# A change to a kernel

A Trainium2 kernel in raw Bass. Each change is traced through the code before it is run; then its result is given, and at the end why.

## The inputs

From the reference program:

~~~python
kernel_name = 'mk_macaron_d1_jaxref_r8_57b42b'
~~~

The reference program's inputs, by name, type and shape:

~~~text
L0_attn_x: float32 [32, 256, 128]
L0_attn_W_qk: float32 [128, 256]
L0_attn_b_qk: float32 [256]
L0_attn_W_v: float32 [128, 256]
L0_attn_b_v: float32 [256]
L0_attn_W_g: float32 [128, 256]
L0_attn_b_g: float32 [256]
L0_attn_W_o: float32 [256, 128]
L0_attn_b_o: float32 [128]
L0_ffn_Wfc_s: float32 [128, 512]
L0_ffn_bfc_s: float32 [512]
L0_ffn_Wproj_s: float32 [512, 128]
L0_ffn_bproj_s: float32 [128]
L0_ffn_Wr: float32 [128, 8]
L0_ffn_Wfc: float32 [8, 128, 512]
L0_ffn_bfc: float32 [8, 512]
L0_ffn_Wproj: float32 [8, 512, 128]
L0_ffn_bproj: float32 [8, 128]
~~~

## The kernel

This version passes the check below. Parts that the changes do not touch are left out, as marked.

~~~python
import math
from contextlib import ExitStack
import numpy as np
import concourse.bass as bass
from concourse import mybir
F32 = mybir.dt.float32
F32R = mybir.dt.float32r
U32 = mybir.dt.uint32
I32 = mybir.dt.int32
ALU = mybir.AluOpType
ACT = mybir.ActivationFunctionType
AX = mybir.AxisListType
ds = bass.ds
P = 128
SEQ = 256
TB = SEQ // P
HEADS, KD, VD = 16, 8, 16
VB = HEADS * VD
HID = 512
NE = 8
EX = NE + 1
JOB = 512
SUB = JOB // P
CH = HID // P
TOKENS = 32 * SEQ
SEQS = TOKENS // SEQ
BLOCKS = TOKENS // P
HALF = BLOCKS // 2
TILES = TOKENS // JOB
GRAIN = JOB // 2
MOST = TOKENS // 2 // GRAIN
PAIR_JOBS = NE // 2
HALF_JOBS = -(-(TOKENS // GRAIN + NE - 1) // 2)
ENTRIES = HALF_JOBS + PAIR_JOBS
JOBS = 2 * HALF_JOBS
LN_EPS = 1e-5
RMS_EPS = float(np.finfo(np.float32).eps)
DENOM_LO, DENOM_HI = 1.0, 50000.0
UP_RING, G_RING = 3, 8
PAIRS = HEADS // 2
QUADS, A_RING = HEADS // 4, 2
ROUTE, PLACE = 12, 42
HALF_TILES = TILES // 2
UP_SETS, STAGES = 3, 3
TURN_AT, SPLIT_AT = (3, 1), 4
COUNT_AT, PLACE_AT = (14, 5), (16, 7)
ROUTING_STEPS = ({12: 7, 13: 6, 15: 1, 17: 12, 18: 12, 19: 12}, {3: 5, 4: 8, 6: 1, 8: 18, 9: 18})
SHARED_FIRST = (TILES, 8)
BESIDE = (HALF_TILES, TILES - 2)
RESTORED = (14, 15, 8, 9, 10, 11, 12, 13)
LATE_SEQS, LATE_BY = 28, 4
LATE_COUNT, LATE_PLACE, LATE_SCATTER = 21, 22, 24
LATE_EACH = 4
LATE_FIRST = LATE_EACH * (SEQS - LATE_SCATTER)
LATE_STEPS = {**{(20, p): 2 for p in range(6)}, (20, 6): 1, (21, 6): 1, (22, 2): 1, (22, 6): 2, (22, 7): 4, (23, 0): 4, (23, 1): 4,
              (23, 2): 4, (23, 3): 3, (23, 4): 3, (23, 5): 2, (23, 6): 2, (23, 7): 3}
CAUSAL = 3 * P
ROW = 2 * HID
UP_ROW, UP_STRIDE = ROW + CH, ROW + 16
C_ID, C_BEFORE, C_IOTA = 0, P, 2 * P
C_LOWER = C_IOTA + NE
C_FULL = C_LOWER + NE * NE
C_EVEN = C_FULL + MOST
C_ENTRY = C_EVEN + PAIR_JOBS
C_END = C_ENTRY + 2 * ENTRIES
def job_order():
    shared = [("shared", t) for t in range(TILES)]
    pairs, whole = ([[("routed", HALF_JOBS * half + k) for k in ks] for half in range(2)]
                    for ks in (range(PAIR_JOBS), range(PAIR_JOBS, HALF_JOBS)))
# ... lines 70 to 75 left out
    for layer in range(2):
# ... lines 77 to 90 left out
def set_users(jobs):
    return {s: (job, i) for job in jobs for i, s in enumerate(job["sets"])}
def down_schedule(jobs):
    users, slots, last = set_users(jobs), {}, -1
    for s, (job, i) in sorted(users.items()):
        free = users[s - 2][0]["n"] + 2 if s >= 2 else 0
        at = min(max(job["n"], free, last + (i > 0)), job["n"] + 1)
        assert at >= free
        slots.setdefault(at, []).append(s)
        last = at
    return slots
def ffn_programs(nc, m):
    keep, pb, sem = m["keep"], m["bank"], m["sem"]
    stats = [keep(f"stats{i}", [P, SUB, 6]) for i in range(2)]
    mv = [keep(f"mv{i}", [P, SUB, 2]) for i in range(2)]
    veps, rstd = keep("veps", [P, SUB]), [keep(f"rstd{i}", [P, SUB]) for i in range(2)]
    shifted = [keep(f"shifted{i}", [P, SUB]) for i in range(2)]
    logits = keep("logits", [P, HALF, NE])
    gap, egap1 = keep("gap", [P, BLOCKS]), keep("egap1", [P, BLOCKS])
# ... lines 110 to 136 left out
    before = const[:, C_BEFORE:C_BEFORE + P]
    def xn_rows(n):
        return (m["xn_early"] if n < HALF else xn_late)[:, n % HALF, :]
    def up_parts(s):
        return w_up[s % UP_SETS][:, 0:HID], w_up[s % UP_SETS][:, HID:ROW]
# ... lines 142 to 163 left out
    cleared, stored, preset = [sem(f"cleared{i}") for i in range(2)], sem("stored"), sem("preset")
    shift_done = sem("shift_done")
    stats_step, var_eps, rstd_done, xn_done = sem("stats_step"), sem("var_eps"), sem("rstd_done"), sem("xn_done")
    xn_turned, xf_done, logits_done = sem("xn_turned"), sem("xf_done"), sem("logits_done")
    route, gap_done, egap_done, gate_step = sem("route"), sem("gap_done"), sem("egap_done"), sem("gate_step")
# ... lines 169 to 180 left out
    STATS = 2 * SUB
    counted_here = {"updates": 0, "combined": 0}
    def rows_of(dram, job):
        at = SUB * (job["k"] % HALF_JOBS)
        return dram[job["half"]][:, at:at + SUB, :]
    def nth_beside(layer, t):
        return t if layer == 0 else TILES + t - BESIDE[1]
    def wait_for_rows(engine, layer, t):
        if layer == 0:
            engine.wait_ge(xn_done, SUB * (t + 1))
        elif t < HALF_TILES:
            engine.wait_ge(late_xn, SUB * (t + 1))
        else:
            engine.wait_ge(xn_done, SUB * (TILES + RESTORED.index(t) + 1))
    def banks_of(q):
        return banks[q == 2]
    def up_weights_at(s):
        return 16 * (s // UP_SETS + 1)
    def gathers(layer, half):
        first = BLOCKS * (2 * layer + half)
        return range(first, first + BLOCKS)
    def block_and_choice(k):
        return k // BLOCKS % 2 * HALF + k % BLOCKS // 2, k % 2
    def sync_const(sp):
        sp.dma_start(const[:], m["const_dram"]).then_inc(loaded_const, 16)
# ... lines 206 to 229 left out
    def sync_save(sp, e):
        sp.wait_ge(w_lo_done, e + 1)
        sp.dma_start(m["up_rows"][:, e, 0:ROW], up_out[e % 2][:].rearrange("p i n -> p (i n)").bitcast(F32)).then_inc(up_saved[e % 2], 16)
    def sync_weights(sp, e):
        if e >= STAGES:
            sp.wait_ge(w_lo_done, e - STAGES + 1)
        up, down = m["w_dram"][e]
        sp.dma_start(stage[e % STAGES][:, 0:HID], up).then_inc(loaded_w[e % STAGES], 16)
        sp.dma_start(stage[e % STAGES][:, HID:].rearrange("p (c n) -> p c n", c=CH), down).then_inc(loaded_w[e % STAGES], 16)
    def sync_clear(sp, half):
        if half == 0:
            sp.wait_ge(preset, 2)
        for t in range(HALF_JOBS):
            sp.dma_start(m["x_slots"][half][:, SUB * t:SUB * (t + 1), :], y_rows[:]).then_inc(cleared[half], 16)
    def load_job(sp, job):
        ordinal = job["ordinal"]
        if ordinal >= 2:
            sp.wait_ge(x_turned, routed_jobs[ordinal - 2]["n"] + 1)
        sp.wait_ge(scattered[job["half"]], 16 * BLOCKS * (job["layer"] + 1))
        sp.dma_start(xj[ordinal % 2][:], rows_of(m["x_slots"], job)).then_inc(x_loaded[ordinal % 2], 16)
    def place_up(sp, job):
        sp.wait_ge(table_done, 2 * job["layer"] + job["half"] + 1)
        for at, s in enumerate(job["sets"]):
            e = sp.value_load(table[0:1, job["entry"] + at:job["entry"] + at + 1], min_val=1, max_val=NE)
            if s >= UP_SETS:
                sp.wait_ge(gelu_done, CH * (users[s - UP_SETS][0]["n"] + 1))
            sp.dma_start(w_up[s % UP_SETS][:].bitcast(F32), m["up_rows"][:, ds(e, 1), 0:UP_ROW].squeeze(1)).then_inc(up_ready[s % UP_SETS], 16)
    def sync_jobs(sp, layer):
        for job in of_layer[layer]:
            if job["routed"] and job["k"] % HALF_JOBS == 0:
                place_up(sp, job)
                load_job(sp, job)
            elif job["routed"]:
                load_job(sp, job)
                place_up(sp, job)
    def sync_store(sp, half):
        for t in range(half * TILES // 2, (half + 1) * TILES // 2):
            sp.wait_ge(combined, gathers(1, half)[0] + 2 * SUB * (t - half * TILES // 2 + 1))
            sp.wait_ge(x_updated, TILES + t + 1)
            sp.dma_start(m["out_dram"][:, SUB * t:SUB * (t + 1), :], x[:, SUB * t:SUB * (t + 1), :]).then_inc(stored, 16)
    def sync_end(sp):
        sp.wait_ge(stored, 16 * TILES)
        for half in range(2):
            sp.wait_ge(cleared[half], 16 * HALF_JOBS)
        sp.wait_ge(y_stored, 16 * 2 * JOBS)
    def turn_rows(pe, layer, t):
        at = nth_beside(layer, t)
        wait_for_rows(pe, layer, t)
        in_head = t < HALF_TILES
# ... lines 279 to 287 left out
    def score_rows(pe, layer, t):
        pe.wait_ge(xf_done, nth_beside(layer, t) + 1)
        if layer == 0 and t == HALF_TILES:
            pe.wait_ge(route, ROUTE + 3)
        for j in range(SUB):
            cols = slice((SUB * (t % HALF_TILES) + j) * NE, (SUB * (t % HALF_TILES) + j + 1) * NE)
            last = pe.matmul(logits_ps[:, cols], xf[t % 2 if t < HALF_TILES else 1][:, j * P:(j + 1) * P], wr[:], start=True, stop=True)
        last.then_inc(logits_done, 1)
    def count_rows(pe, q):
        pe.wait_ge(loaded_const, 16)
        pe.wait_ge(route, PLACE * q + ROUTE)
        for e in range(NE):
            last = pe.matmul(banks_of(q)["counts"][:, e:e + 1], chosen[:, e, :], ones[:, 0:1], start=True, stop=True)
        last.then_inc(counted, 1)
    def total_rows(pe, q):
        pe.wait_ge(route, PLACE * q + ROUTE + 2)
        pe.matmul(banks_of(q)["total"], ones[0:BLOCKS, :], counts[0:BLOCKS, :], start=True, stop=True).then_inc(totalled, 1)
    def place_rows(pe, q):
        position = banks_of(q)["position"]
        pe.wait_ge(route, PLACE * q + ROUTE + 2)
        pe.matmul(position, before, chosen.rearrange("p e c -> p (e c)"), start=True, stop=False)
        pe.matmul(position, ones[0:BLOCKS, :], ahead.rearrange("p e c -> p (e c)"), start=False, stop=True).then_inc(placed, 1)
    def tensor_route(pe):
        pe.wait_ge(loaded_small, 48)
        for t in range(HALF_TILES):
            turn_rows(pe, 0, t)
            if t:
                score_rows(pe, 0, t - 1)
        score_rows(pe, 0, HALF_TILES - 1)
        count_rows(pe, 0)
        total_rows(pe, 0)
        place_rows(pe, 0)
    def tensor_between(pe, layer, i):
        t = BESIDE[layer] + i - TURN_AT[layer]
        if BESIDE[layer] <= t - 1 < TILES:
            score_rows(pe, layer, t - 1)
        if BESIDE[layer] <= t < TILES:
            turn_rows(pe, layer, t)
        if i == COUNT_AT[layer]:
            count_rows(pe, 2 * layer + 1)
        if i == PLACE_AT[layer]:
            total_rows(pe, 2 * layer + 1)
            place_rows(pe, 2 * layer + 1)
    def late_seq(b):
        return b - LATE_BY if 0 <= b - LATE_BY < LATE_SEQS else None
    def late_rows(s, j):
        return xn_rows(TB * s + j) if s < SEQS // 2 else ring[:, TB * (s % 2) + j, :]
    def late_turn(pe, b):
        s = late_seq(b)
        if s is None:
            return
        pe.wait_ge(late_xn, TB * (s + 1))
        for j in range(TB):
            last = pe.transpose(late_ps[:, j * P:(j + 1) * P], late_rows(s, j), ident)
        last.then_inc(late_turned, 1)
# ... lines 343 to 354 left out
    def late_place(pe, b):
        place_rows(pe, 2)
    def late_cleared(pe, b):
        if late_seq(b) is not None:
            pe.wait_ge(late_taken, late_seq(b) + 1)
        if b == LATE_COUNT:
            pe.wait_ge(route, PLACE * 2 + ROUTE + 2)
        if b == LATE_PLACE:
            pe.wait_ge(route, PLACE * 2 + ROUTE + 3)
    def late_placed(pe, b):
        if b == LATE_PLACE:
            pe.wait_ge(position_taken, 1)
    def shares(job):
        return [slice(i * GRAIN, (i + 1) * GRAIN) for i in range(2)] if job["pair"] else [slice(0, JOB)]
    def tensor_jobs(pe, layer):
        def turn(job):
            if job["routed"]:
                pe.wait_ge(x_loaded[job["ordinal"] % 2], 16 * (job["ordinal"] // 2 + 1))
            else:
                wait_for_rows(pe, layer, job["k"])
            for j in range(SUB):
                rows = xj[job["ordinal"] % 2][:, j, :] if job["routed"] else xn_rows(SUB * job["k"] + j)
                last = pe.transpose(t_ps[:, j * P:(j + 1) * P], rows, ident)
            last.then_inc(x_turned, 1)
# ... lines 379 to 414 left out
        def back(job):
            pe.wait_ge(y_taken, job["n"] + 1)
            if not job["first"]:
                earlier = jobs[job["n"] - 1]
                pe.wait_ge(rows_done if earlier["routed"] else x_updated, earlier["ordinal"] + 1)
            for j in range(SUB):
                last = pe.transpose(b_ps[:, j * P:(j + 1) * P], y_sb[:, j * P:(j + 1) * P], ident)
            last.then_inc(y_turned, 1)
# ... lines 423 to 425 left out
        else:
            pe.wait_ge(m["ret_updated"], SEQS)
        turn(mine[0])
        for i, job in enumerate(mine):
# ... lines 430 to 440 left out
    def take_turned(act, layer, t):
        at = nth_beside(layer, t)
        act.wait_ge(xn_turned, at + 1)
        in_head = t < HALF_TILES
        back = 2 if in_head else 1
        if at >= back:
            act.wait_ge(logits_done, at - back + 1)
        act.activation(xf[t % 2 if in_head else 1][:], t_ps if in_head and t % 2 == 0 else turn_ps, ACT.Copy).then_inc(xf_done, 1)
    def round_weights(act, e):
        act.wait_ge(loaded_w[e % STAGES], 32 * (e // STAGES + 1))
        if e > 2:
            act.wait_ge(up_saved[e % 2], 16 * ((e - 1) // 2))
        act.activation((up_out[e % 2] if e else up_shared)[:, 0, :], stage[e % STAGES][:, 0:HID], ACT.Copy)
        act.activation(down_hi[:, e, :], stage[e % STAGES][:, HID:], ACT.Copy).then_inc(w_hi_done, 1)
    def scalar_route(act):
        act.wait_ge(loaded_small, 48)
        for t in range(HALF_TILES):
            take_turned(act, 0, t)
            if t == 3:
                round_weights(act, 0)
    def late_take(act, b):
        s = late_seq(b)
        if s is None:
            return
        act.wait_ge(late_turned, s + 1)
        if s:
            act.wait_ge(late_scored, s)
        act.activation(xf_late[:], late_ps[:, 0:TB * P], ACT.Copy).then_inc(late_xf, 1)
    def restore_rows(act, t):
        act.wait_ge(shift_late, 1)
        for j in range(SUB):
            n = SUB * t + j
            act.activation(xn_rows(n), x[:, n, :], ACT.Identity, bias=shifted_late[:, n - HALF:n - HALF + 1],
                           scale=rstd_late[:, n:n + 1]).then_inc(xn_done, 1)
    def scalar_between(act, layer, i):
        t = RESTORED[i] if layer == 1 and i < len(RESTORED) else BESIDE[0] + i - 2 if layer == 0 else TILES
        if layer == 1 and HALF_TILES <= t < BESIDE[1]:
            restore_rows(act, t)
        elif BESIDE[layer] <= t < TILES:
            act.wait_ge(shift_done, HALF_TILES + t - BESIDE[1] + 1 if layer else t - HALF_TILES + 1)
            for j in range(SUB):
                act.activation(xn_rows(SUB * t + j), x[:, SUB * t + j, :], ACT.Identity, bias=shifted[t % 2][:, j:j + 1],
                               scale=rstd[t % 2][:, j:j + 1]).then_inc(xn_done, 1)
        t = BESIDE[layer] + i - TURN_AT[layer] - 1
        if BESIDE[layer] <= t < TILES:
            take_turned(act, layer, t)
        if layer == 0 and 1 <= i - SPLIT_AT < EX:
            round_weights(act, i - SPLIT_AT)
    def scalar_jobs(act, layer):
        def take_x(job):
            n = job["n"]
            act.wait_ge(x_turned, n + 1)
            if n:
                act.wait_ge(up_done, CH * n)
            act.activation(x_hi[:], t_ps, ACT.Copy).then_inc(x_hi_done, 1)
# ... lines 496 to 522 left out
        def take_y(job):
            n = job["n"]
            act.wait_ge(down_half, 2 * n + 2)
            if job["routed"]:
                act.wait_ge(down_ready, job["sets"][-1] + 1)
            if not job["first"]:
                act.wait_ge(y_turned, n)
            bias = [bias_down[s % 2][:] for s in job["sets"]] or [biases[:, 0, CH:CH + 1]]
            for cols, added in zip(shares(job), bias):
                last = act.activation(y_sb[:, cols], y_ps[:, cols], ACT.Identity, bias=added)
            last.then_inc(y_taken, 1)
        def take_rows(job):
            act.wait_ge(y_turned, job["n"] + 1)
            if job["ordinal"]:
                act.wait_ge(y_stored, 16 * job["ordinal"])
            else:
                for half in range(2):
                    act.wait_ge(cleared[half], 16 * HALF_JOBS)
            act.activation(y_rows[:].rearrange("p j c -> p (j c)"), b_ps, ACT.Copy).then_inc(rows_done, 1)
            act.wait_ge(rows_done, job["ordinal"] + 1)
            act.dma_start(rows_of(m["y_slots"], job), y_rows[:]).then_inc(y_stored, 16)
        mine = of_layer[layer]
        take_x(mine[0])
        for i, job in enumerate(mine):
            if i >= 2:
                take_y(mine[i - 2])
            hidden(job)
            if i + 1 < len(mine):
                take_x(mine[i + 1])
            if i >= 2 and mine[i - 2]["routed"]:
                take_rows(mine[i - 2])
            scalar_between(act, layer, i)
        take_y(mine[-2])
        for s in down_slots.get(mine[-1]["n"] + 1, ()):
            if users[s][0]["layer"] == layer:
                place_down(s)
        if mine[-2]["routed"]:
            take_rows(mine[-2])
        take_y(mine[-1])
        if mine[-1]["routed"]:
            take_rows(mine[-1])
    def vector_preset(dve):
        dve.memset(half_neg[:], -0.5)
        dve.memset(eps[:], LN_EPS)
        dve.memset(euler[:], float(np.e))
        dve.memset(y_rows[:], 0.0).then_inc(preset, 2)
        dve.wait_ge(loaded_small, 48)
    chosen = big[:, 0:JOB].rearrange("p (e c) -> p e c", e=NE)
    ahead = big[0:BLOCKS, JOB:2 * JOB].rearrange("p (e c) -> p e c", e=NE)
    def row_stats(dve, layer, t):
        at = nth_beside(layer, t)
        if layer == 0:
            dve.wait_ge(loaded_x[0 if t < 2 else 1 if t < HALF_TILES else 2], 16)
        if at >= 2:
            dve.wait_ge(rstd_done, at - 1)
        for j in range(SUB):
            dve.bn_stats(stats[t % 2][:, j, :], x[:, SUB * t + j, :]).then_inc(stats_step, 1)
        dve.wait_ge(stats_step, STATS * at + SUB)
        for j in range(SUB):
            dve.bn_aggr(mv[t % 2][:, j, :], stats[t % 2][:, j, :]).then_inc(stats_step, 1)
    def split_weights(dve, e):
        dve.wait_ge(w_hi_done, e + 1)
        up = up_out[e % 2] if e else up_shared
        dve.tensor_tensor(up[:, 1, :], stage[e % STAGES][:, 0:HID], up[:, 0, :].bitcast(F32), ALU.subtract)
        dve.tensor_tensor(down_lo[:, e, :], stage[e % STAGES][:, HID:], down_hi[:, e, :].bitcast(F32), ALU.subtract).then_inc(w_lo_done, 1)
    def vector_between(dve, layer, i, routing):
        t = BESIDE[layer] + i + layer
        if t < TILES:
            row_stats(dve, layer, t)
        t = BESIDE[layer] + i - (1 - layer)
        if BESIDE[layer] <= t < TILES:
            dve.wait_ge(rstd_done, nth_beside(layer, t) + 1)
            if t >= BESIDE[layer] + 2:
                dve.wait_ge(xn_done, SUB * (t - 1))
            dve.scalar_tensor_tensor(shifted[t % 2][:], mv[t % 2][:, :, 0], -1.0, rstd[t % 2][:], ALU.mult, ALU.mult)\
               .then_inc(shift_done, 1)
        if layer == 0 and 2 <= i - SPLIT_AT < EX + 1:
            split_weights(dve, i - SPLIT_AT - 1)
        for _ in range(ROUTING_STEPS[layer].get(i, 0)):
            next(routing, None)
    def choose_and_place(dve, q):
        layer, half = q // 2, q % 2
        base = PLACE * q
        equal, key = (big[:, 2 * JOB + i * HALF * NE:2 * JOB + (i + 1) * HALF * NE].rearrange("p (n e) -> p n e", e=NE) for i in range(2))
        slot_part = big[:, 2 * JOB:3 * JOB].rearrange("p (e c) -> p e c", e=NE)
        beyond = big[:, JOB:2 * JOB].rearrange("p (e c) -> p e c", e=NE)
        passed = big[:, 3 * JOB:3 * JOB + NE * MOST].rearrange("p (n m) -> p n m", m=MOST)
        ended = big[:, 3 * JOB + NE * MOST:3 * JOB + NE * MOST + 2 * ENTRIES * NE].rearrange("p (j w e) -> p j w e", w=2, e=NE)
        wide = [P, HALF, NE]
        iota = const[:, C_IOTA:C_IOTA + NE].unsqueeze(1).to_broadcast(wide)
        if half:
            dve.wait_ge(slots_done, q)
        elif layer == 0:
            dve.memset(ones[:], 1.0)
            dve.wait_ge(loaded_const, 16)
        if layer == 0:
            dve.wait_ge(logits_done, HALF_TILES * (half + 1))
            dve.tensor_copy(logits[:].rearrange("p n e -> p (n e)"), logits_ps).then_inc(route, 1)
        elif half == 0:
            dve.wait_ge(late_taken, SEQS // 2)
            dve.tensor_copy(logits[:], logits_late[:, 0:HALF, :]).then_inc(route, 1)
        else:
            known = TB * LATE_SEQS - HALF
            dve.wait_ge(late_taken, LATE_SEQS)
            dve.tensor_copy(logits[:, 0:known, :], logits_late[:, HALF:TB * LATE_SEQS, :])
            dve.wait_ge(logits_done, nth_beside(1, TILES))
            dve.tensor_copy(logits[:, known:HALF, :].rearrange("p n e -> p (n e)"), logits_ps[:, known * NE:HALF * NE]).then_inc(route, 1)
        yield
        for k in range(2):
            one_hot = chosen.rearrange("p e (k n) -> p k n e", k=2)[:, k]
            dve.wait_ge(route, base + 6 * k + 1)
            dve.tensor_reduce(best[k][:], logits[:], AX.X, ALU.max).then_inc(route, 1)
            yield
            dve.wait_ge(route, base + 6 * k + 2)
            dve.tensor_tensor(equal, logits[:], best[k][:].unsqueeze(2).to_broadcast(wide), ALU.is_equal).then_inc(route, 1)
            yield
            dve.wait_ge(route, base + 6 * k + 3)
            dve.tensor_tensor(key, equal, iota, ALU.mult).then_inc(route, 1)
            yield
            dve.wait_ge(route, base + 6 * k + 4)
            dve.tensor_reduce(number[:], key, AX.X, ALU.min).then_inc(route, 1)
            yield
            dve.wait_ge(route, base + 6 * k + 5)
            dve.tensor_tensor(one_hot, number[:].unsqueeze(2).to_broadcast(wide), iota, ALU.is_equal).then_inc(route, 1)
            yield
            if k == 0:
                dve.wait_ge(route, base + 6)
                dve.scalar_tensor_tensor(logits[:], one_hot, -1e30, logits[:], ALU.mult, ALU.add).then_inc(route, 1)
                yield
        dve.tensor_tensor(gap[:, half * HALF:(half + 1) * HALF], best[1][:], best[0][:], ALU.subtract).then_inc(gap_done, 1)
        yield
        base += ROUTE
        dve.wait_ge(counted, q + 1)
        counts_at, total_at, position = (banks_of(q)[n] for n in ("counts", "total", "position"))
        dve.tensor_copy(counts[0:BLOCKS, :], counts_at).then_inc(route, 1)
        spread = [BLOCKS, NE, BLOCKS]
        dve.tensor_tensor(ahead, counts_at.unsqueeze(2).to_broadcast(spread), before[0:BLOCKS, 0:BLOCKS].unsqueeze(1).to_broadcast(spread),
                          ALU.mult).then_inc(route, 1)
        yield
        if q == 2:
# ... lines 663 to 682 left out
        for w in range(2):
            dve.tensor_tensor(pairs[:, w], parts_of[:, w].unsqueeze(1).to_broadcast([P, NE, NE]), lower, ALU.mult).then_inc(route, 1)
            yield
        dve.wait_ge(route, base + 8)
# ... lines 687 to 712 left out
        dve.wait_ge(route, base + 17)
        dve.tensor_scalar(over[:], expert[:], float(NE), -float(NE), ALU.is_ge, ALU.mult).then_inc(route, 1)
        yield
        dve.wait_ge(route, base + 18)
# ... lines 717 to 723 left out
        yield
        dve.tensor_scalar(first_slot[:], start[:, 1], float(JOB), None, ALU.mult).then_inc(route, 1)
        yield
        dve.tensor_scalar(whole_slots[:], parts_of[:, 1], float(JOB), None, ALU.mult).then_inc(route, 1)
        yield
        dve.wait_ge(route, base + 22)
        dve.scalar_tensor_tensor(shift[:], start[:, 0], float(GRAIN), whole_slots[:], ALU.mult, ALU.subtract).then_inc(route, 1)
        yield
        dve.wait_ge(route, base + 23)
# ... lines 733 to 743 left out
        dve.tensor_tensor(slot_part, position, first_slot[:].unsqueeze(2).to_broadcast(by_column), ALU.add).then_inc(route, 1)
        yield
        dve.wait_ge(route, base + 26)
        dve.tensor_tensor(beyond, beyond, shift[:].unsqueeze(2).to_broadcast(by_column), ALU.mult).then_inc(route, 1)
        yield
        dve.wait_ge(route, base + 27)
        dve.tensor_tensor(slot_part, slot_part, beyond, ALU.add).then_inc(route, 1)
        yield
        dve.wait_ge(route, base + 28)
        dve.tensor_tensor(slot_part, slot_part, chosen, ALU.mult).then_inc(route, 1)
        yield
        dve.wait_ge(route, base + 29)
        dve.tensor_reduce(slot_f[:], slot_part.rearrange("p e c -> p c e"), AX.X, ALU.add).then_inc(route, 1)
        yield
        dve.wait_ge(route, base + 30)
        dve.tensor_copy(slot[:, half * BLOCKS:(half + 1) * BLOCKS], slot_f[:]).then_inc(slots_done, 1)
    def vector_route(dve):
        for t in range(HALF_TILES):
            row_stats(dve, 0, t)
            if t:
                normalise(dve, t - 1)
            if t == 5:
                split_weights(dve, 0)
        normalise(dve, HALF_TILES - 1)
        for _ in choose_and_place(dve, 0):
            pass
    late_routing = {}
    def late_vector(dve, b, p):
        s = late_seq(b)
        if p == 1 and s is not None:
            dve.wait_ge(late_rstd, s + 1)
            if s >= SEQS // 2 + 2:
                dve.wait_ge(late_turned, s - 1)
            for j in range(TB):
                n = TB * s + j
                dve.tensor_scalar(late_rows(s, j), x[:, n, :], mv_late[:, n, 0:1], rstd_late[:, n:n + 1],
                                  ALU.subtract, ALU.mult).then_inc(late_xn, 1)
        if p == 6 and s is not None:
            dve.wait_ge(late_scored, s + 1)
            dve.tensor_copy(logits_late[:, TB * s:TB * s + TB, :].rearrange("p n e -> p (n e)"), late_ps[:, TB * P:TB * P + TB * NE])\
               .then_inc(late_taken, 1)
        s = late_seq(b + 1)
        if p == 6 and s is not None:
            dve.wait_ge(m["ret_updated"], s + 1)
            for j in range(TB):
                dve.bn_stats(stats_late[:, j, :], x[:, TB * s + j, :]).then_inc(late_stats, 1)
            dve.wait_ge(late_stats, 2 * TB * s + TB)
            for j in range(TB):
                dve.bn_aggr(mv_late[:, TB * s + j, :], stats_late[:, j, :]).then_inc(late_stats, 1)
        if (b, p) in LATE_STEPS:
            routing = late_routing.setdefault(2, choose_and_place(dve, 2))
            for _ in range(LATE_STEPS[b, p]):
                next(routing, None)
    def late_stats_of(dve, b):
        if b == SEQS - 2:
            row_stats(dve, 1, BESIDE[1])
    def vector_resume(dve):
        known = TB * LATE_SEQS - HALF
        dve.scalar_tensor_tensor(shifted_late[:, 0:known], mv_late[:, HALF:TB * LATE_SEQS, 0], -1.0, rstd_late[:, HALF:TB * LATE_SEQS],
                                 ALU.mult, ALU.mult).then_inc(shift_late, 1)
    def normalise(dve, t):
        dve.wait_ge(rstd_done, t + 1)
        for j in range(SUB):
            dve.tensor_scalar(xn_rows(SUB * t + j), x[:, SUB * t + j, :], mv[t % 2][:, j, 0:1], rstd[t % 2][:, j:j + 1],
                              ALU.subtract, ALU.mult).then_inc(xn_done, 1)
    def vector_gates(dve, q):
        rows = slice(q % 2 * HALF, (q % 2 + 1) * HALF)
        dve.wait_ge(egap_done, q + 1)
        dve.tensor_scalar(egap1[:, rows], egap[:, rows], 2.0, 2.0, ALU.mult, ALU.add).then_inc(gate_step, 1)
        dve.wait_ge(gate_step, 3 * q + 1)
        dve.reciprocal(gate[:, 0, rows], egap1[:, rows]).then_inc(gate_step, 1)
        dve.wait_ge(gate_step, 3 * q + 2)
        dve.tensor_tensor(gate[:, 1, rows], gate[:, 0, rows], egap[:, rows], ALU.mult).then_inc(gate_step, 1)
        dve.wait_ge(gate_step, 3 * q + 3)
    def combine(dve, k):
        n, choice = block_and_choice(k)
        dve.wait_ge(gathered[k % G_RING], 16 * (k // G_RING + 1))
        dve.wait_ge(x_updated, counted_here["updates"])
        if choice:
            dve.wait_ge(combined, k)
        dve.scalar_tensor_tensor(x[:, n, :], ring[:, k % G_RING, :], gate[:, choice, n:n + 1], x[:, n, :],
                                 ALU.mult, ALU.add).then_inc(combined, 1)
        counted_here["combined"] = k + 1
    def vector_jobs(dve, layer, meanwhile):
        def split_x(job):
            n = job["n"]
            dve.wait_ge(x_hi_done, n + 1)
            dve.tensor_tensor(x_lo[:], t_ps, x_hi[:].bitcast(F32), ALU.subtract).then_inc(x_lo_done, 1)
        def split_h(job, s):
            n = job["n"]
            buf = h[2 * (n % 2) + s]
            dve.wait_ge(gelu_done, CH * n + 2 * s + 2)
            if n:
                dve.wait_ge(down_half, 2 * n - 1 + s)
            dve.tensor_copy(h_hi[s][:], buf[:]).then_inc(hi_done, 1)
            dve.wait_ge(hi_done, 2 * n + s + 1)
            dve.tensor_tensor(h_lo[s][:], buf[:], h_hi[s][:].bitcast(F32), ALU.subtract).then_inc(lo_done, 1)
        def update(job):
            t = job["k"]
            dve.wait_ge(y_turned, job["n"] + 1)
            if counted_here["combined"]:
                dve.wait_ge(combined, counted_here["combined"])
            rows = x[:, SUB * t:SUB * (t + 1), :].rearrange("p j c -> p (j c)")
            dve.scalar_tensor_tensor(rows, b_ps, 0.5, rows, ALU.mult, ALU.add).then_inc(x_updated, 1)
            counted_here["updates"] += 1
        mine, routing = of_layer[layer], choose_and_place(dve, 2 * layer + 1)
        split_x(mine[0])
        for i, job in enumerate(mine):
            if i + 1 < len(mine):
                split_x(mine[i + 1])
            if i >= 2 and not mine[i - 2]["routed"]:
                update(mine[i - 2])
            split_h(job, 0)
            split_h(job, 1)
            vector_between(dve, layer, i, routing)
            meanwhile(i)
        for job in mine[-2:]:
            if not job["routed"]:
                update(job)
    def row_scale(pool, layer, t):
        at = nth_beside(layer, t)
        pool.wait_ge(stats_step, STATS * (at + 1))
        if at:
            pool.wait_ge(rstd_done, at)
        pool.tensor_tensor(veps[:], mv[t % 2][:, :, 1], eps[:], ALU.add).then_inc(var_eps, 1)
        pool.wait_ge(var_eps, at + 1)
        if at >= 2:
            pool.wait_ge(xn_done, SUB * (at - 1))
        pool.tensor_tensor(rstd[t % 2][:], veps[:], half_neg[:], ALU.pow).then_inc(rstd_done, 1)
    def pool_route(pool):
        pool.wait_ge(preset, 1)
        for t in range(HALF_TILES):
            row_scale(pool, 0, t)
    def slots_of(half, k):
        col = half * BLOCKS + (k % 2) * HALF + k // 2
        return bass.IndirectOffsetOnAxis(ap=slot[:, col:col + 1], axis=0)
    def scatter_rows(pool, q, ks):
        layer, half = q // 2, q % 2
        if ks[0] == 0:
            pool.wait_ge(slots_done, q + 1)
            if q == 2:
                pool.wait_ge(late_xn, HALF)
            else:
                pool.wait_ge(xn_done, SUB * (TILES * layer + HALF_TILES * (1 if layer else half + 1)))
            if layer == 0:
                pool.wait_ge(cleared[half], 16 * HALF_JOBS)
        for k in ks:
            if q == 0 and k % 5 == 3 and k // 5 < HALF_TILES:
                row_scale(pool, layer, HALF_TILES + k // 5)
            if q == 2 and k in (LATE_FIRST, LATE_FIRST + 4):
                row_scale(pool, layer, BESIDE[1] + (k > LATE_FIRST))
            pool.indirect_dma_start(m["x_slot_rows"][half], slots_of(half, k), xn_rows(half * HALF + k // 2), None)\
                .then_inc(scattered[half], 16)
    def pool_scatter(pool, q, ks=range(BLOCKS)):
        scatter_rows(pool, q, ks)
        rows = slice(q % 2 * HALF, (q % 2 + 1) * HALF)
        pool.wait_ge(gap_done, q + 1)
        pool.tensor_tensor(egap[:, rows], euler[:, rows], gap[:, rows], ALU.pow).then_inc(egap_done, 1)
    def late_pool(pool, b, place):
        s = late_seq(b + 1)
        if b >= LATE_SCATTER and place:
            at = LATE_EACH * (b - LATE_SCATTER) + (place - 1) * LATE_EACH // 2
            scatter_rows(pool, 2, range(at, at + LATE_EACH // 2))
        if place == 2 and s is not None:
            pool.wait_ge(late_stats, 2 * TB * (s + 1))
            pool.tensor_tensor(veps_late[:], mv_late[:, TB * s:TB * s + TB, 1], eps[:, 0:TB], ALU.add).then_inc(late_var, 1)
            pool.wait_ge(late_var, s + 1)
            pool.tensor_tensor(rstd_late[:, TB * s:TB * s + TB], veps_late[:], half_neg[:, 0:TB], ALU.pow).then_inc(late_rstd, 1)
    def pool_gather(pool, k):
        layer, half = k // (2 * BLOCKS), k // BLOCKS % 2
        pool.wait_ge(y_stored, 16 * (JOBS * layer + HALF_JOBS * (half + 1)))
        if k >= G_RING:
            pool.wait_ge(combined, k - G_RING + 1)
        pool.indirect_dma_start(ring[:, k % G_RING, :], None, m["y_slot_rows"][half], slots_of(half, k % BLOCKS))\
            .then_inc(gathered[k % G_RING], 16)
# ... lines 919 to 925 left out
def retention_programs(nc, m, late):
    sb, pb = m["placed"]("ret", m["region"]), m["bank"]
    def sem(n):
        return m["sem"]("ret_" + n)
    seqs = SEQS
    x, ident = m["x"], m["ident"][:]
    mask = sb("mask", [P, 2 * P])
# ... lines 933 to 955 left out
    stats = sb("stats", [P, TB, 6])
    mv = sb("mv", [P, TB, 2])
    veps = sb("veps", [P, TB])
    rstd = sb("rstd", [P, TB])
    qk = [sb(f"qk{i}", [P, QUADS, 2, SEQ], F32R) for i in range(2)]
    gates = [sb(f"gates{i}", [P, TB, VB]) for i in range(2)]
# ... lines 962 to 972 left out
    split_hi, split_lo, preset = sem("split_hi"), sem("split_lo"), sem("preset")
    stats_step, var_eps, rstd_done, xn_done = sem("stats_step"), sem("var_eps"), sem("rstd_done"), sem("xn_done")
    bias_added = sem("bias_added")
    xn_turned, x_hi_done, x_lo_done = sem("xn_turned"), sem("x_hi_done"), sem("x_lo_done")
# ... lines 977 to 984 left out
    norm_step, root_done, r_gated, norm_applied = sem("norm_step"), sem("root_done"), sem("r_gated"), sem("norm_applied")
    gated_turned, gated_t_done, out_done, x_updated = sem("gated_turned"), sem("gated_t_done"), sem("out_done"), m["ret_updated"]
    jobs_over = 16 * JOBS
    STATS, NORM = 2 * TB, 4
    def first(b):
        return b == 0
    def after(b, n):
        return b > n
    def before_end(b, n):
        return b < seqs - n
    def sync_load(sp):
        for dst, src in ((w_qk[:], m["w_qk_dram"]), (w_vg, m["w_vg_dram"]), (bqk[:], m["b_qk_dram"]),
                         (decay[:].rearrange("p k t -> p (k t)"), m["decay_dram"]),
                         (bvg[:], m["b_vg_dram"].partition_broadcast(P)), (mask[:], m["mask_dram"]),
                         (wo[:], m["w_o_dram"]), (bo[:], m["b_o_dram"].partition_broadcast(P))):
            sp.dma_start(dst, src).then_inc(loaded, 16)
# ... lines 1001 to 1015 left out
    def tensor(pe):
        def turn(b):
            pe.wait_ge(xn_done, TB * (b + 1))
            if isinstance(b, int) and b == 1:
                pe.wait_ge(g_done, 1)
            elif not first(b):
                pe.wait_ge(g_done, b - 1)
            for j in range(TB):
                last = pe.transpose(p_ps[:, 0, j * P:(j + 1) * P], xn[:, j, :], ident)
            last.then_inc(xn_turned, 1)
        def project_qk(b, par):
            pe.wait_ge(x_lo_done, b + 1)
            for k in range(2):
                cols = slice(k * P, (k + 1) * P)
                pe.matmul(p_ps[:, k, :], wqk_hi[:, cols], x_hi[par][:], start=True, stop=False)
                pe.matmul(p_ps[:, k, :], wqk_hi[:, cols], x_lo[par][:], start=False, stop=False)
                last = pe.matmul(p_ps[:, k, :], wqk_lo[:, cols], x_hi[par][:], start=False, stop=True)
            last.then_inc(qk_projected, 1)
        def project_rows(par, cols, done):
            for j in range(TB):
                hi, lo = (part[par][:, j * P:(j + 1) * P] for part in (x_hi, x_lo))
                pe.matmul(p_ps[:, j, :], hi, wvg_hi[:, cols], start=True, stop=False)
                pe.matmul(p_ps[:, j, :], hi, wvg_lo[:, cols], start=False, stop=False)
                last = pe.matmul(p_ps[:, j, :], lo, wvg_hi[:, cols], start=False, stop=True)
            last.then_inc(done, 1)
        def project_v(b, par):
            if first(b):
                pe.wait_ge(f_done, 1)
            elif before_end(b, 1):
                pe.wait_ge(f_done, b + 2)
            else:
                pe.wait_ge(g_done, b)
            project_rows(par, slice(0, VB), v_projected)
        def project_g(b, par):
            pe.wait_ge(v_done, b + 1)
            project_rows(par, slice(VB, 2 * VB), g_projected)
# ... lines 1052 to 1096 left out
        def turn_r(b):
            pe.wait_ge(r_evicted, b + 1)
            if after(b, 1):
                pe.wait_ge(x_updated, b - 1)
            for j in range(TB):
                for k in range(VB // P):
                    last = pe.transpose(t_ps[:, j * VB + k * P:j * VB + (k + 1) * P],
                                        r_turned[:, k * SEQ + j * P:k * SEQ + (j + 1) * P], ident)
            last.then_inc(r_back, 1)
        def turn_sums(b):
            pe.wait_ge(sums_taken, b + 1)
            pe.wait_ge(square_done, b + 1)
            for j in range(TB):
                last = pe.transpose(t_ps[:, j * P:(j + 1) * P], sums[:, j * P:(j + 1) * P], ident)
            last.then_inc(sums_turned, 1)
# ... lines 1112 to 1122 left out
        def project_out(b):
            pe.wait_ge(gated_t_done, b + 1)
            late["late_placed"](pe, b + 3)
            for j in range(TB):
                for k in range(VB // P):
                    last = pe.matmul(t_ps[:, j * P:(j + 1) * P], gated_t[:, k * SEQ + j * P:k * SEQ + (j + 1) * P],
                                     wo[:, k, :], start=(k == 0), stop=(k == VB // P - 1))
            last.then_inc(out_done, 1)
# ... lines 1131 to 1200 left out
    def scalar_prepare(act):
        act.wait_ge(loaded, 128)
        act.activation(wqk_hi[:], w_qk[:], ACT.Copy).then_inc(split_hi, 1)
        act.activation(wvg_hi[:], w_vg, ACT.Copy).then_inc(split_hi, 1)
    def scalar(act):
        def take_x(b, par):
            act.wait_ge(xn_turned, b + 1)
            act.activation(x_hi[par][:], p_ps[:, 0, :], ACT.Copy).then_inc(x_hi_done, 1)
        def round_qk(b):
            act.wait_ge(f_done, b + 1)
            if not first(b):
                act.wait_ge(qk_spread, 64 * b)
            act.activation(parts[:, :, 0, :], f[:], ACT.Copy).then_inc(hi_done, 1)
        def take_off(b, p):
            act.wait_ge(mask_done, PAIRS * b + p + 1)
            heads = slice(2 * (p % 2), 2 * (p % 2) + 2)
            act.activation(masked[p // 2][:, heads, 2 * P:3 * P], s_ps[:, p % 2, :, 3 * P:4 * P], ACT.Copy).then_inc(off_done, 1)
        def magnitudes(b, q):
            act.wait_ge(off_done, PAIRS * b + 2 * q + 2)
            if not first(b) or q >= A_RING:
                act.wait_ge(summed, QUADS * b + q - A_RING + 1)
            act.activation(absed[q % A_RING][:], masked[q][:], ACT.Abs).then_inc(abs_done, 1)
        def evict_r(b):
            act.wait_ge(mixed, 2 * (b + 1))
            if not first(b):
                act.wait_ge(r_back, b)
            act.activation(r_turned[:], r_ps, ACT.Copy).then_inc(r_evicted, 1)
        def take_r(b, par):
            act.wait_ge(r_back, b + 1)
            if after(b, 1):
                act.wait_ge(gated_turned, b - 1)
            act.activation(r_sb[par][:], t_ps, ACT.Copy).then_inc(r_taken, 1)
            if after(b, 1):
                act.wait_ge(out_done, b - 1)
            act.activation(square[:], t_ps, ACT.Square).then_inc(square_done, 1)
        def take_sums(b):
            act.wait_ge(summed, QUADS * (b + 1))
            if not first(b):
                act.wait_ge(sums_turned, b)
            act.activation(sums[:], a_ps[:, 0:SEQ], ACT.Copy).then_inc(sums_taken, 1)
        def take_gated(b):
            act.wait_ge(gated_turned, b + 1)
            if before_end(b, 1):
                act.wait_ge(norm_step, NORM * (b + 1) + 3)
            act.activation(gated_t[:], t_ps, ACT.Copy).then_inc(gated_t_done, 1)
# ... lines 1246 to 1296 left out
    def vector(dve, meanwhile):
        def prep_stats(b):
            if not first(b):
                dve.wait_ge(rstd_done, b)
                dve.wait_ge(xn_done, TB * b)
            for j in range(TB):
                dve.bn_stats(stats[:, j, :], x[:, ds(TB * b + j, 1), :].squeeze(1)).then_inc(stats_step, 1)
            dve.wait_ge(stats_step, STATS * b + TB)
            dve.memset(carrier[:], 0.0)
            for j in range(TB):
                dve.bn_aggr(mv[:, j, :], stats[:, j, :]).then_inc(stats_step, 1)
        def prep_normalise(b):
            dve.wait_ge(rstd_done, b + 1)
            dve.wait_ge(stats_step, STATS * (b + 1))
            if not first(b):
                dve.wait_ge(xn_turned, b)
            for j in range(TB):
                dve.tensor_scalar(xn[:, j, :], x[:, ds(TB * b + j, 1), :].squeeze(1), mv[:, j, 0:1],
                                  rstd[:, j:j + 1], ALU.subtract, ALU.mult).then_inc(xn_done, 1)
        def split_x(b, par):
            dve.wait_ge(x_hi_done, b + 1)
            dve.tensor_tensor(x_lo[par][:], p_ps[:, 0, :], x_hi[par][:].bitcast(F32), ALU.subtract).then_inc(x_lo_done, 1)
        def fold_decay(b):
            dve.wait_ge(qk_projected, b + 1)
            if not first(b):
                dve.wait_ge(lo_done, b)
            for k in range(2):
                last = dve.scalar_tensor_tensor(f[:, k, :], p_ps[:, k, :], bqk[:, k:k + 1], decay[:, k, :], ALU.add, ALU.mult)
            last.then_inc(f_done, 1)
        def split_qk(b):
            dve.wait_ge(hi_done, b + 1)
            dve.tensor_tensor(parts[:, :, 1, :], f[:], parts[:, :, 0, :].bitcast(F32), ALU.subtract).then_inc(lo_done, 1)
        def take_v(b, par):
            dve.wait_ge(v_projected, b + 1)
            if after(b, 1):
                dve.wait_ge(mixed, 2 * (b - 1))
            pairs = "p (q i d) -> p q i d"
            for j in range(TB):
                last = dve.tensor_tensor(v[par][:, j, :, 0:3:2, :], p_ps[:, j, :].rearrange(pairs, q=PAIRS, i=2),
                                         bvg[:, 0:VB].rearrange(pairs, q=PAIRS, i=2), ALU.add)
            last.then_inc(v_done, 1)
        def take_g(b, par):
            dve.wait_ge(g_projected, b + 1)
            if after(b, 1):
                dve.wait_ge(r_gated, b - 1)
            dve.tensor_tensor(gates[par][:], p_ps, bvg[:, VB:2 * VB].unsqueeze(1).to_broadcast([P, TB, VB]), ALU.add)\
               .then_inc(g_done, 1)
        def apply_mask(b, p):
            dve.wait_ge(scored, PAIRS * b + p + 1)
            if not first(b):
                dve.wait_ge(mixed, 2 * (b - 1) + p // 4 + 1)
                dve.wait_ge(abs_done, QUADS * (b - 1) + p // 2 + 1)
            heads = slice(2 * (p % 2), 2 * (p % 2) + 2)
            dve.tensor_tensor(masked[p // 2][:, heads, 0:2 * P], s_ps[:, p % 2, :, P:3 * P],
                              mask[:].unsqueeze(1).to_broadcast([P, 2, 2 * P]), ALU.mult).then_inc(mask_done, 1)
        def norm_denominator(b):
            base = NORM * b
            dve.wait_ge(sums_turned, b + 1)
            if not first(b):
                dve.wait_ge(norm_step, base)
            taken = t_ps[:, 0:SEQ].rearrange("p (j i k) -> p j i k", j=TB, k=32)[:, :, :, 0:QUADS]
            dve.tensor_scalar(denom[:].rearrange("p (j k i) -> p j i k", j=TB, i=4), taken, DENOM_LO, DENOM_HI,
                              ALU.max, ALU.min).then_inc(norm_step, 1)
            dve.wait_ge(norm_step, base + 1)
            dve.scalar_tensor_tensor(denom[:], denom[:], RMS_EPS, denom[:], ALU.mult, ALU.mult).then_inc(norm_step, 1)
        def norm_power(b):
            base = NORM * b
            dve.wait_ge(norm_step, base + 2)
            dve.wait_ge(square_done, b + 1)
            if not first(b):
                dve.wait_ge(norm_applied, b)
            dve.tensor_reduce(ssum[:], square[:].rearrange("p (h d) -> p h d", d=VD), AX.X, ALU.add).then_inc(norm_step, 1)
            dve.wait_ge(norm_step, base + 3)
            dve.scalar_tensor_tensor(ssum[:], ssum[:], 1.0 / VD, denom[:], ALU.mult, ALU.add).then_inc(norm_step, 1)
        def norm_apply(b, par):
            wide = r_sb[par][:].rearrange("p (h d) -> p h d", d=VD)
            dve.wait_ge(r_gated, b + 1)
            dve.wait_ge(root_done, b + 1)
            dve.tensor_tensor(wide, wide, ssum[:].unsqueeze(2).to_broadcast([P, TB * HEADS, VD]), ALU.mult)\
               .then_inc(norm_applied, 1)
        def update(b):
            dve.wait_ge(out_done, b + 1)
            dve.wait_ge(bias_added, b + 1)
            rows = x[:, ds(TB * b, TB), :].rearrange("p j c -> p (j c)")
            dve.tensor_tensor(rows, t_ps[:, 0:SEQ], rows, ALU.add).then_inc(x_updated, 1)
# ... lines 1382 to 1433 left out
    def gpsimd(pool, meanwhile):
        def prep_rstd(b):
            pool.wait_ge(stats_step, STATS * (b + 1))
            if not first(b):
                pool.wait_ge(xn_done, TB * b)
            pool.tensor_tensor(veps[:], mv[:, :, 1], eps[:], ALU.add).then_inc(var_eps, 1)
            pool.wait_ge(var_eps, b + 1)
            pool.tensor_tensor(rstd[:], veps[:], half_neg[:], ALU.pow).then_inc(rstd_done, 1)
        def add_bias(b):
            pool.wait_ge(xn_done, TB * (b + 1))
            rows = x[:, ds(TB * b, TB), :]
            pool.tensor_tensor(rows, rows, bo[:].unsqueeze(1).to_broadcast([P, TB, P]), ALU.add).then_inc(bias_added, 1)
        def apply_gates(b, par):
            pool.wait_ge(r_taken, b + 1)
            pool.wait_ge(g_done, b + 1)
            flat = r_sb[par][:].rearrange("p (j c) -> p j c", j=TB)
            pool.tensor_tensor(flat, flat, gates[par][:], ALU.mult).then_inc(r_gated, 1)
        def root(b):
            pool.wait_ge(norm_step, NORM * (b + 1))
            pool.tensor_tensor(ssum[:], ssum[:], power[:], ALU.pow).then_inc(root_done, 1)
# ... lines 1454 to 1480 left out
def build(nc, x, const, mask, decay, w_qk, b_qk, w_vg, b_vg, w_o, b_o, wfc_s, wproj_s, wr, wfc, wproj, biases,
          x_slots, y_slots, up_rows, qk_copies, out):
    ctx = ExitStack()
    with ctx:
        def sb(n, shape, dt=F32):
            return ctx.enter_context(nc.sbuf_tensor(n, shape, dt))
        def sem(n):
            return ctx.enter_context(nc.semaphore(n))
        psum = ctx.enter_context(nc.psum_tensor("psum", [P, 8, 512], F32))
        def bank(k, count=1):
            return psum[:, k:k + count, :].rearrange("p k c -> p (k c)")
        def placed(prefix, start):
            at = [start]
            def allocate(n, shape, dt=F32):
                t = nc.alloc_sbuf_tensor_at(f"{prefix}_{n}", shape, dt, offset=at[0])
                at[0] += -(-4 * math.prod(shape[1:]) // 32) * 32
                assert at[0] <= nc.sbuf_top, (prefix, n, at[0], nc.sbuf_top)
                return t
            return allocate
        m = {
            "sem": sem, "bank": bank, "placed": placed, "ret_updated": sem("ret_x_updated"),
            "y_stored": sem("y_stored"), "gathered": [sem(f"gathered{i}") for i in range(G_RING)],
            "x": sb("x", [P, BLOCKS, P]),
# ... lines 1504 to 1525 left out
        def spread(ks, i, start, each):
            return ks[max(0, (i - start) * each):max(0, (i - start + 1) * each)]
        @block.sync
        def _(sp):
            ffn["sync_load"](sp)
            ffn["sync_jobs"](sp, 0)
            ret["sync_load"](sp)
            ret["sync"](sp)
            sp.wait_ge(ret["x_updated"], SEQS)
            ffn["sync_jobs"](sp, 1)
            ffn["sync_store"](sp, 0)
            ffn["sync_store"](sp, 1)
            ffn["sync_end"](sp)
        @block.tensor
        def _(pe):
            ffn["tensor_route"](pe)
            ffn["tensor_jobs"](pe, 0)
            ret["tensor"](pe)
            ffn["tensor_jobs"](pe, 1)
        @block.scalar
        def _(act):
            ffn["scalar_route"](act)
            ffn["scalar_jobs"](act, 0)
            ret["scalar_prepare"](act)
            ret["scalar"](act)
            ffn["scalar_jobs"](act, 1)
# ... lines 1552 to 1556 left out
                def meanwhile(i):
                    if i == first_gather:
                        ffn["vector_gates"](dve, 2 * layer)
                        ffn["vector_gates"](dve, 2 * layer + 1)
                    for k in spread(gathers(layer, 0), i, first_gather, 4):
                        ffn["combine"](dve, k)
                    if layer == 1:
                        for k in spread(gathers(1, 1), i, last_gather, 4):
                            ffn["combine"](dve, k)
                            remaining.remove(k)
                return meanwhile
            def in_retention(b, p):
                for k in spread(gathers(0, 1), 2 * b + p - 1, 0, 2) if p in (1, 2) else ():
                    ffn["combine"](dve, k)
                ffn["late_vector"](dve, b, p)
# ... lines 1572 to 1583 left out
            def in_retention(b, place):
                for k in gathers(0, 1)[4 * (b + 1) + place:4 * (b + 1) + (4 if place == 2 else place + 1)]:
                    ffn["pool_gather"](pool, k)
                ffn["late_pool"](pool, b, place)
# ... lines 1588 to 1600 left out
def causal_mask():
    tri = np.triu(np.ones((P, P)))
    return np.concatenate([tri, tri], axis=1).astype(np.float32)
def decay_factors():
    gamma = (1.0 - 2.0 ** (-5.0 - np.arange(HEADS)))[:, None]
    at = np.arange(SEQ)[None, :]
    scale = np.sqrt((1.0 - gamma ** (at + 1)) / (1.0 - gamma))
    both = np.stack([gamma ** (at - P) / scale, gamma ** (P - at)], axis=1)
    return np.repeat(both, KD, axis=0).reshape(P, 2 * SEQ).astype(np.float32)
# ... lines 1610 to 1623 left out
def kernel(L0_attn_x, L0_attn_W_qk, L0_attn_b_qk, L0_attn_W_v, L0_attn_b_v, L0_attn_W_g, L0_attn_b_g,
# ... lines 1625 to 1651 left out
    for name, a in arrays.items():
        a = np.ascontiguousarray(a)
        feeds[f"in_{name}"] = a
        args.append(nc.dram_tensor(f"in_{name}", a.shape, mybir.dt.from_np(a.dtype), kind="ExternalInput").ap())
    for name in ("x_slots", "y_slots"):
        args.append([nc.dram_tensor(f"{name}{half}", (HALF_JOBS * JOB, P), F32).ap() for half in range(2)])
    args.append(nc.dram_tensor("up_rows", (EX * P, UP_STRIDE), F32).ap())
    args.append(nc.dram_tensor("qk_copies", (4 * P, 2 * SEQ), F32).ap())
    args.append(nc.dram_tensor("out", feeds["in_x"].shape, F32, kind="ExternalOutput").ap())
# ... lines 1661 to 1664 left out
~~~

## The check

Each version is built for the chip and then run in the instruction-level simulator with its race detector on. The run must end, and the outputs must be finite and agree with the reference within bounds. A version can fail by a data race, a semaphore race, a deadlock, NaN or inf, wrong values, a read of memory that it has not written, or a refusal by the build. The simulator fills memory that was never written with NaN and refuses most reads of bytes that still belong to an earlier tile.

## Change 1, to the kernel above

~~~diff
--- before.py
+++ after.py
@@ -585,17 +585,19 @@
         up = up_out[e % 2] if e else up_shared
         dve.tensor_tensor(up[:, 1, :], stage[e % STAGES][:, 0:HID], up[:, 0, :].bitcast(F32), ALU.subtract)
         dve.tensor_tensor(down_lo[:, e, :], stage[e % STAGES][:, HID:], down_hi[:, e, :].bitcast(F32), ALU.subtract).then_inc(w_lo_done, 1)
+    def shift_rows(dve, layer, t):
+        dve.wait_ge(rstd_done, nth_beside(layer, t) + 1)
+        if t >= BESIDE[layer] + 2:
+            dve.wait_ge(xn_done, SUB * (t - 1))
+        dve.scalar_tensor_tensor(shifted[t % 2][:], mv[t % 2][:, :, 0], -1.0, rstd[t % 2][:], ALU.mult, ALU.mult)\
+           .then_inc(shift_done, 1)
     def vector_between(dve, layer, i, routing):
-        t = BESIDE[layer] + i + layer
-        if t < TILES:
+        t = BESIDE[layer] + i
+        if layer == 0 and t < TILES:
             row_stats(dve, layer, t)
-        t = BESIDE[layer] + i - (1 - layer)
-        if BESIDE[layer] <= t < TILES:
-            dve.wait_ge(rstd_done, nth_beside(layer, t) + 1)
-            if t >= BESIDE[layer] + 2:
-                dve.wait_ge(xn_done, SUB * (t - 1))
-            dve.scalar_tensor_tensor(shifted[t % 2][:], mv[t % 2][:, :, 0], -1.0, rstd[t % 2][:], ALU.mult, ALU.mult)\
-               .then_inc(shift_done, 1)
+        t = BESIDE[layer] + i - 1
+        if layer == 0 and BESIDE[layer] <= t < TILES:
+            shift_rows(dve, layer, t)
         if layer == 0 and 2 <= i - SPLIT_AT < EX + 1:
             split_weights(dve, i - SPLIT_AT - 1)
         for _ in range(ROUTING_STEPS[layer].get(i, 0)):
@@ -801,6 +803,8 @@
         known = TB * LATE_SEQS - HALF
         dve.scalar_tensor_tensor(shifted_late[:, 0:known], mv_late[:, HALF:TB * LATE_SEQS, 0], -1.0, rstd_late[:, HALF:TB * LATE_SEQS],
                                  ALU.mult, ALU.mult).then_inc(shift_late, 1)
+        row_stats(dve, 1, BESIDE[1] + 1)
+        shift_rows(dve, 1, BESIDE[1])
     def normalise(dve, t):
         dve.wait_ge(rstd_done, t + 1)
         for j in range(SUB):
@@ -848,6 +852,8 @@
             counted_here["updates"] += 1
         mine, routing = of_layer[layer], choose_and_place(dve, 2 * layer + 1)
         split_x(mine[0])
+        if layer == 1:
+            shift_rows(dve, 1, BESIDE[1] + 1)
         for i, job in enumerate(mine):
             if i + 1 < len(mine):
                 split_x(mine[i + 1])
~~~

### Trace

1. The diff, hunk by hunk.
 - Hunk 1 factors `shift_rows(dve, layer, t)` out of `vector_between`. It touches `shifted`, `mv`, `rstd`, `rstd_done`, `xn_done` and `shift_done`. `vector_between` keeps `row_stats` and the shift for layer 0 only.
 - Hunk 2 appends `row_stats(dve, 1, BESIDE[1] + 1)` and `shift_rows(dve, 1, BESIDE[1])` to `vector_resume`. They touch `x`, `stats[1]`, `mv[1]`, `stats_step`, `shifted[0]` and `shift_done`.
 - Hunk 3 puts `shift_rows(dve, 1, BESIDE[1] + 1)` in `vector_jobs` for layer 1, after `split_x(mine[0])`. It touches `shifted[1]` and `shift_done`.

2. Constants. TOKENS is 8192, so TILES = 16, HALF_TILES = 8, SEQS = 32, SUB = 4, TB = 2 and `BESIDE` = (8, 14). `nth_beside(1, 14)` = 16 and `nth_beside(1, 15)` = 17. STATS in these programs is 8.

3. Layer 0 after hunk 1. Old: `row_stats` at 8 + i + 0, shift at 8 + i - 1. New: the same expressions. At i = 0 tile 8 gets stats and nothing is shifted; at i = 4 it is stats 12 and shift 11; at i = 8 it is shift 15. Nothing changes there, and the routing steps and `split_weights` are untouched.

4. Layer 1, which tiles are served. Old: `late_stats_of` at b = 30 does stats 14, i = 0 does stats 15 then shift 14, and i = 1 does shift 15. New: stats 14 at b = 30, then stats 15 and shift 14 in the resume, then shift 15 before the job loop. Each tile is served once and in the same order 14, 15. ACT waits `shift_done` for 8 + 0 + 1 = 9 and then 10. Layer 0 leaves 8, so 9 means `shifted[0]` and 10 means `shifted[1]`. The counts agree.

5. Can shift 14 hang in the resume? It waits `rstd_done` ≥ 17, which is `row_scale(pool, 1, 14)`. That call sits in `scatter_rows` at k = LATE_FIRST = 4 * (32 - 24) = 32. `late_pool` reaches at most k = 31 at b = 31, so k = 32 belongs to the Pool tail, whose call is in lines left out. The row scale needs `stats_step` ≥ 8 * 17 = 136, given by stats 14 at b = 30, `rstd_done` ≥ 16, and `xn_done` ≥ 4 * 15 = 60, both reached in layer 0. None of these asks for a later Vector instruction, so the printed lines show no cycle.

6. Can shift 15 hang? It waits `rstd_done` ≥ 18, from k = 36. That needs `stats_step` ≥ 144, which the resume has already issued, and `xn_done` ≥ 4 * 16 = 64, which layer 0 gives in full. The scatters between k = 32 and 36 wait for nothing on Vector beyond that. `split_x(mine[0])` before it waits for `x_hi_done`, from ACT after PE's `x_turned`, and those wait for neither shift. No cycle here.

7. Overwrites of the small tiles. `row_stats(1, 15)` writes `stats[1]` and `mv[1]` after `rstd_done` ≥ at - 1 = 16, so Pool has read `mv[1]` of layer 0's tile 15. `shifted[0]` and `shifted[1]` were last read by ACT for layer 0's tiles 14 and 15, before the whole of retention; the `xn_done` waits of 60 and 64 in `row_scale` order those reads before `rstd_done` 17 and 18. The writes to `shifted` are closed.

8. Reads in the shifts. Shift 14 reads `mv[0]`, written by Vector's own `bn_aggr`; Pool waited `stats_step` 136 before posting `rstd_done` 17, so the wait on 17 orders it. Shift 15 reads `mv[1]` behind 18, which follows 144. Inside `row_stats`, `bn_aggr` waits `stats_step` ≥ 8 * 17 + 4 = 140, after four `bn_stats`. These dependencies each carry a semaphore.

9. The moved read of `x`. `dve.bn_stats(stats[t % 2][:, j, :], x[:, SUB * t + j, :])` with t = 15 reads blocks 60, 61, 62 and 63. These are sequences 30 and 31. Their last writer is retention's `update(b)`: `dve.tensor_tensor(rows, t_ps[:, 0:SEQ], rows, ALU.add).then_inc(x_updated, 1)`, with `x_updated` equal to `m["ret_updated"]`. Blocks 60 and 61 are ready at 31, blocks 62 and 63 at 32. Which wait now stands between those writes and the read?

10. The old path. Stats 15 ran inside `vector_between` at i = 0, after `split_x(mine[0])`, whose `dve.wait_ge(x_hi_done, n + 1)` follows ACT's `x_turned`, which follows PE's `turn(mine[0])`, issued after `pe.wait_ge(m["ret_updated"], SEQS)`. So Vector had observed 32 through PE and ACT before it read `x`.

11. The new path. `row_stats` skips `loaded_x` for layer 1 and waits only `rstd_done` ≥ 16, a value from layer 0. The operation before it in `vector_resume` reads `mv_late` and `rstd_late`, with no wait. `split_x(mine[0])` now comes later. The last visible Vector wait on `ret_updated` is in `late_vector`, for s at most 27, hence 28. PE's `turn_r(31)` waits `x_updated` ≥ 30 only, so what Vector learns through PE's printed waits before `update(31)` does not cover 32, and `update(31)` cannot be covered by a wait issued before it.

12. Does program order on Vector suffice? The Trainium skill's Vector engine page says that the DRAIN does not make a same-engine read-after-write safe; a semaphore is one remedy, and one intervening Vector operation also removed the stale reads measured. The `shift_late` operation is such an intervening one, so silicon may escape. The check, however, looks for an ordering, and the code treats this very dependency as needing one: `dve.wait_ge(m["ret_updated"], s + 1)` precedes `bn_stats` of rows that the same engine updated. `dve.wait_ge(hi_done, 2 * n + s + 1)` does likewise between two adjacent Vector operations.

13. Unprinted lines. The Vector block's calls between retention and `vector_resume`, and the tail of retention's `vector`, are left out. A wait for 32 there cannot be ruled out, but no printed line needs one: before the change `vector_resume` touched no `x`. By the same token, stats 14 at b = 30 reads sequences 28 and 29 and needs 30, a value that PE's `turn_r(31)` can carry; that call is not altered.

14. Legality. All operands are the old ones in old tiles, with no new space and no new PSUM access. ACT's reads of `x` for tiles 14 and 15 are still behind `x_turned` and `shift_done`.

15. Weighing. Counts, coverage and progress all hold. The fault is the read of `x` blocks 60 to 63 in `vector_resume`, ahead of every printed wait that establishes `ret_updated` = 32; the old position inherited that ordering from `split_x`. It is met on every schedule, since the missing order is static. The forecast is a data race on `x` between retention's last `update` and the `bn_stats` of tile 15, subject to a hidden wait.

Verdict before the run: it fails with a data race (chance of passing: 21 in 100).

### Result

The version failed with a data race.

~~~text
RaceCondition: Single-core race (core 0)
READ(x) without proper synchronization with prior op WRITE(x) which is DVE instruction #1866, but this READ is only synchronized with DVE instructions through #1865.
Prior Instruction I-24829 : DVE TensorTensor wait:S[ret_bias_added]>=32 out=[dt.float32@x_set+7936:[[8192, 128], [1, 256]]] in=[dt.float32@psum_set+3072:[[4096, 128], [1, 256]], dt.float32@x_set+7936:[[8192, 128], [1, 256]]] op=AluOpType.add  update:S[ret_x_updated]++1
Current Instruction I-24834 : DVE BNStats out=[dt.float32@stats1_set+12:[[24, 128], [1, 6]]] in=[dt.float32@x_set+7936:[[8192, 128], [1, 128]]]  update:S[stats_step]++1
~~~

## Trying a fix

Step 11 already found this: the READ is `bn_stats` at j = 2 (`stats1_set+12`), on block 62 (7936 / 128); the WRITE, DVE #1866 writing `x` at +7936, is retention's `update(31)`. The resume must wait for `ret_updated` at `SEQS` before these statistics.

~~~diff
--- before.py
+++ after.py
@@ -804,4 +804,5 @@
         dve.scalar_tensor_tensor(shifted_late[:, 0:known], mv_late[:, HALF:TB * LATE_SEQS, 0], -1.0, rstd_late[:, HALF:TB * LATE_SEQS],
                                  ALU.mult, ALU.mult).then_inc(shift_late, 1)
+        dve.wait_ge(m["ret_updated"], SEQS)
         row_stats(dve, 1, BESIDE[1] + 1)
         shift_rows(dve, 1, BESIDE[1])
~~~

The wait for 32 covers `update(31)`, which the trace of instructions places earlier on the same engine, so it asks for nothing later and should not deadlock. All later counts stay as they were. The remaining risk is a fault hidden by the first one: `shift_rows` for tile 14 now waits on the Pool tail, partly left out, before the layer-1 jobs. The printed waits there form no cycle, so a pass is likely. Chance of passing: 88 in 100.

The patched version passed the check.

The pass confirms that a wait for 32 orders the read after `update(31)` and that the run ends without deadlock; the patched version was not run on a chip. It cures the fault and gives up no part of the change: both shifts and the statistics stay where the change put them. Blocks 60 and 61 need only 31, yet they share the wait. That the Pool tail posts what tile 14's shift needs rested on left-out lines, as the forecast half admits; the run bears it out.

## Why change 1 failed

The deciding rule, from the race message and the Trainium skill's Vector engine page: issue order on Vector does not make a read-after-write safe. Before the change, `x_hi_done` in `split_x(mine[0])` carried PE's wait for 32 to this read. The page also measured one intervening operation removing stale data, and at least three visible ones stand here. Harm on a chip is therefore doubtful and not run.

The trace in hindsight. The forecast was right. Steps 9 to 11 decided it.

Step 15 is too wide: "the read of `x` blocks 60 to 63". Blocks 60 and 61 need only 31; the reported read is of block 62, against a write of 62 and 63.

Step 13 left open a hidden wait for 32 in the unprinted lines; the message excludes one. Its remark that stats 14 can get its 30 from `turn_r(31)` is a guess about unprinted order. The no-cycle findings of steps 5 and 6 rested partly on the unprinted Pool tail; the patched version keeps both shifts where they are and ends.

To carry over. When a read is moved earlier on the Vector engine, find the wait through which its old place learned that the last write had completed, even if that engine made the write, and check that a wait that shows this, or, if that engine made the write, an explicit drain on it after the write, still precedes it.
